# A change to a kernel

A Trainium2 kernel in Tile for eight cores. Each change is traced through the code before it is run; then its result is given, and at the end why.

## The inputs

From the reference program:

~~~python
kernel_name = 'mk_seq_preln_d2_jaxref_r8_d6b3ec'
~~~

The reference program's inputs, by name, type and shape, before any split over the cores:

~~~text
L0_attn_x: bfloat16 [2, 1024, 128]
L0_attn_Wq: bfloat16 [16, 64, 128]
L0_attn_bq: bfloat16 [16, 64]
L0_attn_Wk: bfloat16 [16, 64, 128]
L0_attn_bk: bfloat16 [16, 64]
L0_attn_Wv: bfloat16 [16, 64, 128]
L0_attn_bv: bfloat16 [16, 64]
L0_attn_proj: bfloat16 [1024, 128]
L0_ffn_W: bfloat16 [128, 128]
L0_ffn_Wp: bfloat16 [32, 128]
L0_ffn_bp: bfloat16 [32]
L0_ffn_sim: bfloat16 [32, 4]
L0_ffn_temp: bfloat16 [1]
L0_ffn_Wd0: bfloat16 [1, 128]
L0_ffn_Wu0: bfloat16 [128, 1]
L0_ffn_Wd1: bfloat16 [2, 128]
L0_ffn_Wu1: bfloat16 [128, 2]
L0_ffn_Wd2: bfloat16 [4, 128]
L0_ffn_Wu2: bfloat16 [128, 4]
L0_ffn_Wd3: bfloat16 [8, 128]
L0_ffn_Wu3: bfloat16 [128, 8]
L1_attn_W_k: bfloat16 [128, 128]
L1_attn_W_v: bfloat16 [128, 128]
L1_attn_W_o: bfloat16 [128, 128]
L1_ffn_Wr1: bfloat16 [128, 32]
L1_ffn_br1: bfloat16 [32]
L1_ffn_Wr2: bfloat16 [32, 8]
L1_ffn_br2: bfloat16 [8]
L1_ffn_Ws1: bfloat16 [128, 512]
L1_ffn_bs1: bfloat16 [512]
L1_ffn_Ws2: bfloat16 [512, 128]
L1_ffn_bs2: bfloat16 [128]
L1_ffn_We1: bfloat16 [8, 128, 512]
L1_ffn_be1: bfloat16 [8, 512]
L1_ffn_We2: bfloat16 [8, 512, 128]
L1_ffn_be2: bfloat16 [8, 128]
~~~

## The kernel

This version passes the check below. Parts that the changes do not touch are left out, as marked.

~~~python
import numpy as np
from contextlib import ExitStack
import concourse.bass as bass
from concourse import mybir
from concourse.masks import make_identity
F32 = mybir.dt.float32
BF16 = mybir.dt.bfloat16
F16 = mybir.dt.float16
ACTF = mybir.ActivationFunctionType
ALU = mybir.AluOpType
AX = mybir.AxisListType
EPS = 1e-5
GROUPS = [list(range(8))]
def input_shard_spec():
    heads = ("core_b", "hbm")
    return {
        "L0_attn_x": ("core_a", None, None),
        "L0_attn_Wq": (heads, None, None),
        "L0_attn_Wk": (heads, None, None),
        "L0_attn_Wv": (heads, None, None),
        "L0_attn_bq": (heads, None),
        "L0_attn_bv": (heads, None),
    }
class _Once:
    def __init__(self, pool):
        self.pool, self.tiles = pool, {}
    def tile(self, shape, dt, name):
        if name not in self.tiles:
            self.tiles[name] = self.pool.tile(shape, dt, name=name)
        return self.tiles[name]
def kernel(tc, ins, outs):
    with ExitStack() as ctx:
        _kernel(ctx, tc, ins, outs)
def _kernel(ctx, tc, ins, outs):
    nc = tc.nc
    out = outs[0]
    sb = _Once(ctx.enter_context(tc.tile_pool(name="sb", bufs=1)))
    psS = ctx.enter_context(tc.tile_pool(name="psS", bufs=2, space=bass.MemoryType.PSUM))
    psZ = ctx.enter_context(tc.tile_pool(name="psZ", bufs=1, space=bass.MemoryType.PSUM))
    psM = ctx.enter_context(tc.tile_pool(name="psM", bufs=2, space=bass.MemoryType.PSUM))
    pP = ctx.enter_context(tc.tile_pool(name="pP", bufs=6))
    nc.scalar.preload_act_table_set("natural_log_exp_and_others")
    def after(inst, earlier):
        tc.add_manual_dep(inst.ins, earlier.ins.name,
                          mybir.DependencyInfo(mybir.DependencyClass.NoSync, mybir.DependencyReason.DATA), reason="order")
    def sps(shape, dt=F32):
        return psS.tile(shape, dt, name="s_ps", tag="s")
    def mps(shape, dt=F32):
        return psM.tile(shape, dt, name="m_ps", tag="m")
    x = ins["L0_attn_x"]
    xb = sb.tile([128, 8, 128], BF16, name="xb")
# ... lines 52 to 54 left out
    pj = sb.tile([128, 16, 128], BF16, name="pj")
    wqkv = sb.tile([128, 3, 2, 128], BF16, name="wqkv")
    for i, nme in enumerate(("Wq", "Wk", "Wv")):
        nc.sync.dma_start(out=wqkv[:, i], in_=ins["L0_attn_" + nme][:, :, :].rearrange("(a two) d e -> (two d) a e", two=2))
    bqT = sb.tile([128, 2], BF16, name="bqT")
    with nc.allow_non_contiguous_dma(reason="small"):
        nc.sync.dma_start(out=bqT[:], in_=ins["L0_attn_bq"][:, :].rearrange("(a two) d -> (two d) a", two=2))
    bvT = sb.tile([128, 2], BF16, name="bvT")
# ... lines 63 to 65 left out
    wb1 = sb.tile([128, 128], BF16, name="wb1")
    nc.sync.dma_start(out=wb1[:], in_=ins["L0_ffn_W"][:, :])
    wb2 = sb.tile([64, 128], BF16, name="wb2")
    wu = sb.tile([128, 32], BF16, name="wu")
# ... lines 70 to 72 left out
    ident = sb.tile([128, 128], BF16, name="ident")
    make_identity(nc, ident[:])
    identh = sb.tile([128, 128], F16, name="identh")
# ... lines 76 to 80 left out
    sim = sb.tile([32, 4], BF16, name="sim")
    bp = sb.tile([32, 1], BF16, name="bp")
    temp = sb.tile([32, 1], BF16, name="temp")
    bpb = sb.tile([128, 32], BF16, name="bpb")
# ... lines 85 to 91 left out
    xo = sb.tile([128, 2, 128], BF16, name="xo")
    xov = x[0, bass.ds((pid_sp % 4) * 256, 256), :].rearrange("(h u) d -> h u d", h=4)
    for j in range(2):
        for a in range(2):
            nc.sync.dma_start(out=xo[64 * j + 32 * a:64 * j + 32 * a + 32, 0, :], in_=xov[2 * a + j, 0:32])
            for m in range(2):
                r0 = 64 * m + 32 * j + 16 * a
                nc.sync.dma_start(out=xo[r0:r0 + 16, 1, :], in_=xov[2 * a + j, 32 + 16 * m:48 + 16 * m])
    wc = sb.tile([128, 3, 128], BF16, name="wc")
    for i, nme in enumerate(("L1_attn_W_k", "L1_attn_W_v", "L1_attn_W_o")):
        nc.sync.dma_start(out=wc[:, i, :], in_=ins[nme][:, :])
    wkc = sb.tile([16, 128], BF16, name="wkc")
    nc.sync.dma_start(out=wkc[:], in_=ins["L1_attn_W_k"][bass.ds(pid_sp * 16, 16), :])
    w1 = sb.tile([128, 9, 512], BF16, name="w1")
    w1b = sb.tile([128, 9, 512], BF16, name="w1b")
    w2 = sb.tile([128, 9, 4, 128], BF16, name="w2")
# ... lines 108 to 111 left out
    wr1 = sb.tile([128, 32], BF16, name="wr1")
    wr1b = sb.tile([128, 32], BF16, name="wr1b")
    nc.sync.dma_start(out=wr1[:], in_=ins["L1_ffn_Wr1"][:, :])
    nc.sync.dma_start(out=wr1b[:], in_=ins["L1_ffn_Wr1"][127, :].partition_broadcast(128))
    wr2 = sb.tile([33, 8], BF16, name="wr2")
    nc.sync.dma_start(out=wr2[0:32, :], in_=ins["L1_ffn_Wr2"][:, :])
    nc.sync.dma_start(out=wr2[32:33, :], in_=ins["L1_ffn_br2"][:].unsqueeze(0))
    b2 = sb.tile([9, 128], BF16, name="b2")
# ... lines 120 to 123 left out
    nmask = sb.tile([128, 128], BF16, name="nmask")
# ... lines 125 to 127 left out
    epsc = sb.tile([128, 1], F32, name="epsc")
    nc.vector.memset(epsc[:], EPS)
    V = sb.tile([128, 8, 4, 65], F16, name="V")
    nc.gpsimd.memset(V[:, :, :, 64:65], 1.0)
    bdm = sb.tile([128, 128], BF16, name="bdm")
# ... lines 133 to 138 left out
    ones32 = sb.tile([32, 32], F32, name="ones32")
    nc.gpsimd.memset(ones32[:], 1.0)
    KA = sb.tile([128, 32, 32], BF16, name="KA")
    QA = sb.tile([128, 32, 32], BF16, name="QA")
    KT = sb.tile([128, 1024], BF16, name="KT")
    QTz = [sb.tile([128, 1024], BF16, name=f"QTz{g}") for g in range(4)]
# ... lines 145 to 150 left out
    perm = sb.tile([128, 2, 256], F32, name="perm")
    nc.gpsimd.memset(perm[:], 0.0)
    permv = perm[:].rearrange("p k (a j u) -> p k j a u", a=2, j=2)
    for j in range(2):
        nc.gpsimd.tensor_copy(out=permv[:, 0, j, :, 0:32], in_=ident[:, 64 * j:64 * j + 64].rearrange("p (a u) -> p a u", a=2))
        for m in range(2):
            nc.gpsimd.tensor_copy(out=permv[:, 1, j, :, 32 + 16 * m:48 + 16 * m],
                                  in_=ident[:, 64 * m + 32 * j:64 * m + 32 * j + 32].rearrange("p (a u) -> p a u", a=2))
    def rstd_act(rs, var):
        nc.scalar.activation(rs, var, ACTF.Ln, bias=epsc[:])
        return nc.scalar.activation(rs, rs, ACTF.Exp, scale=-0.5)
    rs_exp = [None, None]
    xn = sb.tile([128, 8, 128], F16, name="xn")
    xnT = sb.tile([128, 1024], F16, name="xnT")
    A16 = sb.tile([128, 2, 2, 128], F16, name="A16")
    cb = sb.tile([128, 2, 2], F32, name="cb")
    wvT = sb.tile([128, 256], BF16, name="wvT")
    qT = [sb.tile([128, 1024], F16, name=f"qT{h}") for h in range(4)]
    x1 = [sb.tile([128, 128], F32, name=f"x1_{k}") for k in range(2)]
    zn = [sb.tile([128, 8, 2, 64], F16, name=f"zn{a}") for a in range(2)]
    bvf = sb.tile([128, 2], F32, name="bvf")
    nc.gpsimd.tensor_copy(out=bvf[:], in_=bvT[:])
    zs2 = [sb.tile([128, n], F16, name=f"zs{m}") for m, n in enumerate((1024, 512, 512))]
    dens = sb.tile([128, 4, 8], F32, name="dens")
    warm = sb.tile([128, 512], BF16, name="warm")
    nc.vector.memset(warm[:], 0.0)
    w_ps = psZ.tile([128, 512], F32, name="w_ps", tag="z1")
# ... lines 178 to 180 left out
    def a_ln(q):
        st = sb.tile([128, 4, 6], F32, name=f"stA{q}")
        mv = sb.tile([128, 4, 2], F32, name=f"mvA{q}")
        rs = sb.tile([128, 4], F32, name=f"rsA{q}")
        nm = sb.tile([128, 4], F32, name=f"nmA{q}")
# ... lines 186 to 201 left out
    def a_transpose(q):
        t_ps = mps([128, 512], F16)
        for k in range(4):
            nc.tensor.transpose(t_ps[:, 128 * k:128 * (k + 1)], xn[:, 4 * q + k, :], identh[:])
        if q == 0:
            xT0[0] = nc.vector.tensor_copy(out=xnT[:, 0:512], in_=t_ps[:])
        else:
            nc.scalar.copy(out=xnT[:, 512:1024], in_=t_ps[:])
# ... lines 210 to 223 left out
    def a_wv():
        wv_ps = mps([128, 256], BF16)
        for a in range(2):
            nc.tensor.transpose(wv_ps[:, 128 * a:128 * a + 128], wqkv[:, 2, a, :], ident[:])
        nc.vector.tensor_copy(out=wvT[:], in_=wv_ps[:])
    def make_q(h, o, act):
        q_ps = mps([128, 512])
        sl = slice(512 * o, 512 * o + 512)
        nc.tensor.matmul(q_ps[:], lhsT=A16[:, h % 2, h // 2, :], rhs=xnT[:, sl], start=True, stop=True)
        c = cb[:, h % 2, h // 2:h // 2 + 1]
        if act:
            nc.scalar.activation(qT[h][:, sl], q_ps[:], ACTF.Identity, bias=c)
        else:
            nc.vector.tensor_scalar(out=qT[h][:, sl], in0=q_ps[:], scalar1=c, scalar2=None, op0=ALU.add)
    def make_v(k2):
        v_ps = mps([128, 2, 256])
        for o in range(2):
            nc.tensor.matmul(v_ps[:, o, :], lhsT=xnT[:, 256 * k2 + 128 * o:256 * k2 + 128 * o + 128], rhs=wvT[:],
                             start=True, stop=True)
        dst = V[:, 2 * k2:2 * k2 + 2, :, 0:64]
        src = v_ps[:].rearrange("p o (h d) -> p o h d", h=4)
        if k2 % 2 == 0:
            nc.scalar.copy(out=dst, in_=src)
        else:
            nc.vector.tensor_copy(out=dst, in_=src)
    NB = [(0, 4), (4, 2), (6, 2)]
    CH = [(0, slice(0, 128)), (1, slice(0, 64)), (1, slice(64, 128))]
    PIECES = [[[(0, 0, 4, 0), (1, 1, 4, 512), (3, 3, 4, 896)], [(2, 2, 4, 0)]],
              [[(i, 4, 6, 256 * i) for i in range(4)], [(4, 4, 6, 0), (5, 5, 6, 256)]],
              [[(i, 6, 8, 256 * i) for i in range(4)], [(4, 6, 8, 0), (5, 6, 8, 256), (6, 6, 8, 512), (7, 7, 8, 768)]]]
    safe = [False]
    identf = sb.tile([128, 128], F32, name="identf")
    mxs = sb.tile([128, 32], F32, name="mxs")
    nmx = sb.tile([32, 128], F32, name="nmx")
# ... lines 258 to 269 left out
        t_ps = mps([32, 128])
        nc.tensor.matmul(t_ps[:], lhsT=mxs[:], rhs=identf[:], start=True, stop=True)
        nc.vector.tensor_scalar(out=nmx[:], in0=t_ps[:], scalar1=-1.0, scalar2=None, op0=ALU.mult)
    def scores(h, pieces):
        s_ps = sps([128, 1024])
        for i, lo, hi, o in pieces:
            nc.tensor.matmul(s_ps[:, o:o + 128 * (hi - lo)], lhsT=xnT[:, 128 * i:128 * i + 128],
                             rhs=qT[h][:, 128 * lo:128 * hi], start=True, stop=(i != lo), skip_group_check=True)
            if i == lo:
                nc.tensor.matmul(s_ps[:, o:o + 128], lhsT=ident[:], rhs=nmask[:], start=False, stop=True, skip_group_check=True)
            if safe[0]:
                for blk in range(lo, hi):
                    row = 8 * h + blk
                    nc.tensor.matmul(s_ps[:, o + 128 * (blk - lo):o + 128 * (blk - lo) + 128],
                                     lhsT=identf[0:32, row:row + 1].to_broadcast([32, 128]), rhs=nmx[:],
                                     start=False, stop=True, skip_group_check=True)
        used = max(o + 128 * (hi - lo) for _, lo, hi, o in pieces)
        p_sb = pP.tile([128, 1024], BF16, name="p_sb", tag="p")
        nc.scalar.activation(p_sb[:, 0:used], s_ps[:, 0:used], ACTF.Exp, scale=0.125)
        return p_sb
    def pv(m, h, part, p_sb, z):
        first = part == 0
        b0 = NB[m][0]
        for i, lo, hi, o in PIECES[m][part]:
            for sblk in range(hi - 1, lo - 1, -1):
                nc.tensor.matmul(z[:, sblk - b0, :], lhsT=p_sb[:, o + 128 * (sblk - lo):o + 128 * (sblk - lo) + 128],
                                 rhs=V[:, i, h, :], start=first, stop=False, skip_group_check=True)
                first = False
    def znorm(m, h, z):
        b0, nb = NB[m]
        d = dens[:, h, b0:b0 + nb]
        nc.vector.tensor_copy(out=d, in_=z[:, 0:nb, 64])
        rd = pP.tile([128, 4], F32, name="rd", tag="rd")
        nc.vector.reciprocal(out=rd[:, 0:nb], in_=d)
        nc.vector.tensor_tensor(out=zn[h // 2][:, b0:b0 + nb, h % 2, :], in0=z[:, 0:nb, 0:64],
                                in1=rd[:, 0:nb].unsqueeze(2).to_broadcast([128, nb, 64]), op=ALU.mult)
    def ztrans(m, a):
        b0, nb = NB[m]
        t_ps = mps([128, 512], F16)
        for k in range(nb):
            nc.tensor.transpose(t_ps[:, 128 * k:128 * k + 128], zn[a][:, b0 + k].rearrange("p j d -> p (j d)"), identh[:])
        w = 128 * nb
        nc.vector.tensor_scalar(out=zs2[m][:, w * a:w * a + w], in0=t_ps[:, 0:w], scalar1=bvf[:, a:a + 1], scalar2=None, op0=ALU.add)
    def proj(m):
        k, r = CH[m]
        n = (r.stop - r.start) // 2
        o2 = sps([128, 2, 512])
        o_ps = [o2[:, j, 0:128] for j in range(2)]
        rows = [slice(r.start + n * j, r.start + n * j + n) for j in range(2)]
        for j16 in range(16):
            for j in range(2):
                q = slice(64 * j, 64 * j + 64)
                nc.tensor.matmul(o_ps[j][rows[j], :], lhsT=zs2[m][q, j16::16], rhs=pj[q, j16, :],
                                 start=(j16 == 0), stop=(j16 == 15), tile_position=(64 * j, rows[j].start))
        for j in range(2):
            nc.vector.scalar_tensor_tensor(out=x1[k][rows[j], :], in0=o_ps[j][rows[j], :], scalar=0.125, in1=xo[rows[j], k, :],
                                           op0=ALU.mult, op1=ALU.add)
    RB = 196
    rhsB = sb.tile([128, RB], F16, name="rhsB")
    biasB = sb.tile([128, 36], F32, name="biasB")
    wuT = sb.tile([32, 128], BF16, name="wuT")
    wcT = sb.tile([128, 3, 128], BF16, name="wcT")
    G = sb.tile([128, 128], BF16, name="G")
    wkcT = sb.tile([128, 16], BF16, name="wkcT")
    def prep_weights():
        simf = sb.tile([32, 4], F32, name="simf")
        sq = sb.tile([32, 4], F32, name="simsq")
# ... lines 337 to 340 left out
        nrm = sb.tile([32, 4], F32, name="nrm")
# ... lines 342 to 344 left out
        sc = sb.tile([32, 1], F32, name="sc")
        nc.gpsimd.tensor_scalar(out=sc[:], in0=temp[:], scalar1=float(np.log(1.0 / 0.01)), scalar2=None, op0=ALU.min)
        nc.scalar.activation(sc[:], sc[:], ACTF.Exp)
        bp128 = sb.tile([32, 128], BF16, name="bp128")
        nc.gpsimd.tensor_copy(out=bp128[:], in_=bp[:].to_broadcast([32, 128]))
        simn = sb.tile([32, 4], F16, name="simn")
# ... lines 351 to 371 left out
    def prep_c():
        c_ps = mps([128, 400], BF16)
        for i in range(3):
            nc.tensor.transpose(c_ps[:, 128 * i:128 * i + 128], wc[:, i, :], ident[:])
        nc.tensor.transpose(c_ps[:, 384:400], wkc[:], ident[0:16, 0:16])
        nc.vector.tensor_copy(out=wcT[:].rearrange("p a b -> p (a b)"), in_=c_ps[:, 0:384])
        nc.vector.tensor_copy(out=wkcT[:], in_=c_ps[:, 384:400])
        yield
        g_ps = mps([128, 128])
        nc.tensor.matmul(g_ps[:], lhsT=wcT[:, 1, :], rhs=wcT[:, 0, :], start=True, stop=True)
        mg = sb.tile([128, 128], BF16, name="mg")
        nc.vector.scalar_tensor_tensor(out=mg[:], in0=g_ps[:], scalar=float(1.0 / np.sqrt(8.0)), in1=bdm[:],
                                       op0=ALU.mult, op1=ALU.mult)
        yield
        g2_ps = mps([128, 128])
        nc.tensor.matmul(g2_ps[:], lhsT=mg[:], rhs=wcT[:, 2, :], start=True, stop=True)
        nc.vector.tensor_copy(out=G[:], in_=g2_ps[:])
    def prep_ffn():
        subs = [nc.gpsimd.tensor_tensor(out=wr1[:], in0=wr1[:], in1=wr1b[:], op=ALU.subtract)]
        nc.sync.dma_start(out=wr1[127:128, :], in_=ins["L1_ffn_br1"][:].unsqueeze(0))
        for e in range(9):
            subs.append(nc.gpsimd.tensor_tensor(out=w1[:, e, :], in0=w1[:, e, :], in1=w1b[:, e, :], op=ALU.subtract))
        for sub in subs:
            tc.add_manual_dep(sub.ins, qa_copy[0].ins.name,
                              mybir.DependencyInfo(mybir.DependencyClass.NoSync, mybir.DependencyReason.DATA), reason="late")
        nc.sync.dma_start(out=w1[127:128, 0:8, :], in_=ins["L1_ffn_be1"][:, :].unsqueeze(0))
        nc.sync.dma_start(out=w1[127:128, 8, :], in_=ins["L1_ffn_bs1"][:].unsqueeze(0))
    x2 = sb.tile([128, 2, 128], F32, name="x2")
    x2nT = [sb.tile([128, 128 if m == 0 else 64], BF16, name=f"x2nT{m}") for m in range(3)]
    every = [sb.tile([128, 8, 128 if m == 0 else 64], BF16, name=f"every{m}") for m in range(3)]
    def lnorm(src, dst, r, tag):
        st = sb.tile([128, 6], F32, name=f"st_{tag}")
        mv = sb.tile([128, 2], F32, name=f"mv_{tag}")
        rs = sb.tile([128, 1], F32, name=f"rs_{tag}")
        nc.vector.bn_stats(out=st[r], in_=src)
        nc.vector.bn_aggr(out=mv[r], in_=st[r])
        nc.scalar.activation(rs[r], mv[r, 1:2], ACTF.Ln, bias=epsc[r])
        nc.scalar.activation(rs[r], rs[r], ACTF.Exp, scale=-0.5)
        nc.vector.tensor_scalar(out=dst, in0=src, scalar1=mv[r, 0:1], scalar2=rs[r], op0=ALU.subtract, op1=ALU.mult)
    def stage_b(m):
        k, r = CH[m]
        n = r.stop - r.start
        xk = x1[k]
        x1n = sb.tile([128, 128], F16, name=f"x1n{m}")
        lnorm(xk[r], x1n[r], r, f"b{m}")
        yield
        yield
        t_ps = mps([128, 128], F16)
        nc.tensor.transpose(t_ps[:, 0:n], x1n[r], identh[r, r])
        x1nT = sb.tile([128, 128], F16, name=f"x1nT{m}")
        nc.vector.tensor_copy(out=x1nT[:, 0:n], in_=t_ps[:, 0:n])
        yield
        b_ps = mps([128, RB])
        nc.tensor.matmul(b_ps[r], lhsT=x1nT[:, 0:n], rhs=rhsB[:], start=True, stop=True)
        pr = sb.tile([128, 36], F32, name=f"pr{m}")
        nc.vector.tensor_tensor(out=pr[r], in0=b_ps[r, 128:164], in1=biasB[r], op=ALU.add)
        psq = sb.tile([128, 32], F32, name=f"psq{m}")
        pn = sb.tile([128, 1], F32, name=f"pn{m}")
        nc.scalar.activation(psq[r], pr[r, 0:32], ACTF.Square, accum_out=pn[r])
        mx = sb.tile([128, 1], F32, name=f"mxb{m}")
        nc.vector.tensor_reduce(out=mx[r], in_=pr[r, 32:36], axis=AX.X, op=ALU.max)
        lg = sb.tile([128, 4], F32, name=f"lg{m}")
        nc.vector.tensor_scalar(out=lg[r], in0=pr[r, 32:36], scalar1=mx[r], scalar2=None, op0=ALU.subtract)
        gate = sb.tile([128, 4], F32, name=f"gate{m}")
        nc.vector.tensor_scalar(out=gate[r], in0=lg[r], scalar1=0.0, scalar2=None, op0=ALU.is_ge)
        hd = sb.tile([128, 32], BF16, name=f"hd{m}")
        nc.vector.tensor_tensor(out=hd[r].rearrange("p (g r) -> p g r", g=4),
                                in0=b_ps[r, 164:196].rearrange("p (g r) -> p g r", g=4),
                                in1=gate[r].unsqueeze(2).to_broadcast([n, 4, 8]), op=ALU.mult)
        nc.vector.tensor_scalar(out=pn[r], in0=pn[r], scalar1=1e-24, scalar2=None, op0=ALU.max)
        nc.scalar.activation(pn[r], pn[r], ACTF.Ln)
        nc.scalar.activation(pn[r], pn[r], ACTF.Exp, scale=-0.5)
        ex = sb.tile([128, 4], F32, name=f"ex{m}")
        se = sb.tile([128, 1], F32, name=f"se{m}")
        nc.scalar.activation(ex[r], lg[r], ACTF.Exp, scale=pn[r], accum_out=se[r])
        nc.vector.tensor_tensor(out=xk[r], in0=xk[r], in1=b_ps[r, 0:128], op=ALU.add)
        yield
        h_ps = mps([32, 128], BF16)
        hdT = sb.tile([32, 128], BF16, name=f"hdT{m}")
        nc.tensor.transpose(h_ps[:, 0:n], hd[r], ident[r, r])
        nc.vector.tensor_copy(out=hdT[:, 0:n], in_=h_ps[:, 0:n])
        yield
        l_ps = mps([128, 128])
        nc.tensor.matmul(l_ps[r], lhsT=hdT[:, 0:n], rhs=wuT[:], start=True, stop=True)
        nc.vector.reciprocal(out=se[r], in_=se[r])
        nc.vector.scalar_tensor_tensor(out=x2[r, k, :], in0=l_ps[r], scalar=se[r], in1=xk[r], op0=ALU.mult, op1=ALU.add)
        x2n = sb.tile([128, 128], BF16, name=f"x2n{m}")
        lnorm(x2[r, k, :], x2n[r], r, f"c{m}")
        yield
        yield
        t2_ps = mps([128, 128], BF16)
        nc.tensor.transpose(t2_ps[:, 0:n], x2n[r], ident[r, r])
        nc.vector.tensor_copy(out=x2nT[m][:], in_=t2_ps[:, 0:n])
        with tc.collective(replica_groups=GROUPS, shared_outs=[every[m][:]], sems=1) as cc:
            (recv,) = cc.sems
            inc = cc.remote_dma_broadcast_einops(every[m][:], x2nT[m][:], remote_sem=recv, repeat="R p f -> S p R f")
            cc.wait_inc(recv, inc, acquire=[every[m][:]])
        yield
    qa_copy = [None]
    def c_prep(m):
        b0, nb = NB[m]
        q_ps = mps([128, 4, 2, 16])
        for c in range(nb):
            for b in range(2):
                src = every[0][:, 4 * b + c, :] if m == 0 else every[m][:, 4 * b + 2 * c:4 * b + 2 * c + 2, :].rearrange("p r f -> p (r f)")
                nc.tensor.matmul(q_ps[:, c, b, :], lhsT=src, rhs=wkcT[:], start=True, stop=True)
        KAf = KA[:, 4 * b0:4 * (b0 + nb)]
        QAf = QA[:, 4 * b0:4 * (b0 + nb)]
        nc.vector.tensor_copy(out=KAf[:, :, 0:8], in_=q_ps[:, 0:nb].rearrange("p c b (h k) -> p (c b h) k", h=2))
        qa_copy[0] = nc.gpsimd.tensor_copy(out=QAf[:, :, 0:8], in_=KAf[:, :, 0:8])
        sqt = sb.tile([128, 16, 8], F32, name=f"sqt{m}")[:, 0:4 * nb]
        nc.vector.tensor_tensor(out=sqt, in0=KAf[:, :, 0:8], in1=KAf[:, :, 0:8], op=ALU.mult)
        ssq = sb.tile([128, 16], F32, name=f"ssq{m}")[:, 0:4 * nb]
        nc.vector.tensor_reduce(out=ssq, in_=sqt, axis=AX.X, op=ALU.add)
        nc.vector.tensor_scalar(out=KAf[:, :, 8], in0=ssq, scalar1=-0.5, scalar2=None, op0=ALU.mult)
        nc.vector.scalar_tensor_tensor(out=KAf[:, :, 9], in0=ssq, scalar=-0.5, in1=KAf[:, :, 8],
                                       op0=ALU.mult, op1=ALU.subtract)
        nc.vector.tensor_copy(out=QAf[:, :, 10:12], in_=KAf[:, :, 8:10])
        yield
        yield
        t_ps = sps([128, 2, 1024], BF16)
        for c in range(nb):
            nc.tensor.transpose(t_ps[:, 0, 128 * c:128 * c + 128], KAf[:, 4 * c:4 * c + 4].rearrange("p g k -> p (g k)"), ident[:])
            nc.tensor.transpose(t_ps[:, 1, 128 * c:128 * c + 128], QAf[:, 4 * c:4 * c + 4].rearrange("p g k -> p (g k)"), ident[:])
        w = 128 * nb
        sl = slice(128 * b0, 128 * b0 + w)
        nc.scalar.copy(out=KT[:, sl], in_=t_ps[:, 0, 0:w])
        for g in range(4):
            r = slice(32 * g, 32 * g + 32)
            if g < 3:
                nc.vector.tensor_copy(out=QTz[g][r, sl], in_=t_ps[r, 1, 0:w])
            else:
                nc.scalar.copy(out=QTz[g][r, sl], in_=t_ps[r, 1, 0:w])
        ready[m] = True
        yield
    csc = float(2.0 / np.sqrt(8.0))
    cx = [None, None]
    def c_exp(pieces):
        s_ps = sps([128, 1024])
        for g, i, lo, hi, o in pieces:
            nc.tensor.matmul(s_ps[:, o:o + 128 * (hi - lo)], lhsT=KT[:, 128 * i:128 * i + 128],
                             rhs=QTz[g][:, 128 * lo:128 * hi], start=True, stop=True)
        used = max(o + 128 * (hi - lo) for _, _, lo, hi, o in pieces)
        e = pP.tile([128, 1024], BF16, name="e_sb", tag="e", bufs=12)
        nc.scalar.activation(e[:, 0:used], s_ps[:, 0:used], ACTF.Exp, scale=csc)
        return e
    def pvmm(g, kblk, lo, hi, rhs, start=False):
        r = slice(32 * g, 32 * g + 32)
        t = cx[lo // 4]
        lo4 = lo % 4
        nc.tensor.matmul(t[r, 128 * lo4:128 * (lo4 + hi - lo)], lhsT=KA[:, 4 * kblk + g, :], rhs=rhs,
                         start=start, stop=False, skip_group_check=True, tile_position=(0, 32 * g))
    def transposes(e, cols, dst):
        t_ps = mps([128, 1024], BF16)
        for m, o in enumerate(cols):
            nc.tensor.transpose(t_ps[:, 128 * m:128 * m + 128], e[:, o:o + 128], ident[:])
        nc.vector.tensor_copy(out=dst, in_=t_ps[:, 0:128 * len(cols)])
    clock = [0]
    due = []
    sides = []
    def side_step():
        for gen in list(sides):
            try:
                next(gen)
            except StopIteration:
                sides.remove(gen)
    def tick():
        for item in [d for d in due if d[0] <= clock[0]]:
            due.remove(item)
            item[1]()
        side_step()
        clock[0] += 1
    def later(lag, fn):
        due.append((clock[0] + lag, fn))
        due.sort(key=lambda d: d[0])
    ready = [False] * 3
    def need(m):
        while not ready[m]:
            tick()
    def triangle4():
        need(0)
        es, ets = {}, {}
        for g in range(4):
            es[g] = c_exp([(g, 0, 0, 4, 0), (g, 1, 1, 4, 512), (g, 3, 3, 4, 896)])
            ets[g] = pP.tile([128, 1024], BF16, name="et_sb", tag="et", bufs=8)
            later(2, lambda g=g: transposes(es[g], [128, 256, 640, 384, 768], ets[g][:, 0:640]))
            tick()
        e2 = c_exp([(g, 2, 2, 4, 256 * g) for g in range(4)])
        et2 = pP.tile([128, 1024], BF16, name="et_sb", tag="et", bufs=8)
        later(2, lambda: transposes(e2, [128, 384, 640, 896], et2[:, 0:512]))
        def up():
            for i, lo, o in ((0, 0, 0), (1, 1, 512), (3, 3, 896)):
                for g in range(4):
                    pvmm(g, i, lo, 4, es[g][:, o:o + 128 * (4 - lo)], start=(i == 0))
            for g in range(4):
                pvmm(g, 2, 2, 4, e2[:, 256 * g:256 * g + 256])
        def low():
            for j, lo, hi, o in ((1, 0, 1, 0), (2, 0, 2, 128), (3, 0, 2, 384)):
                for g in range(4):
                    pvmm(g, j, lo, hi, ets[g][:, o:o + 128 * (hi - lo)])
            for g in range(4):
                pvmm(g, 3, 2, 3, et2[:, 128 * g:128 * g + 128])
        later(2, up)
        later(3, low)
        tick()
    def rect4(b0, first):
        need(b0 // 2 - 1)
        es, ets = {}, {}
        for g in range(4):
            es[g] = c_exp([(g, i, b0, b0 + 2, 256 * i) for i in range(4)])
            ets[g] = pP.tile([128, 1024], BF16, name="et_sb", tag="et", bufs=8)
            later(2, lambda g=g: transposes(es[g], [256 * i + 128 * j for j in range(2) for i in range(4)], ets[g][:]))
            if g < 3:
                tick()
        def up():
            for i in range(4):
                for g in range(4):
                    pvmm(g, i, b0, b0 + 2, es[g][:, 256 * i:256 * i + 256], start=(first and i == 0))
        def low():
            for j in range(2):
                for g in range(4):
                    pvmm(g, b0 + j, 0, 4, ets[g][:, 512 * j:512 * j + 512])
        later(2, up)
        later(3, low)
        tick()
    def rect2():
        es, ets = {}, {}
        for a in range(2):
            es[a] = c_exp([(2 * a + gg, 4 + i, 6, 8, 512 * gg + 256 * i) for gg in range(2) for i in range(2)])
            ets[a] = pP.tile([128, 1024], BF16, name="et_sb", tag="et", bufs=8)
            later(2, lambda a=a: transposes(es[a], [512 * gg + 256 * i + 128 * j for gg in range(2) for j in range(2) for i in range(2)],
                                            ets[a][:]))
            if a == 0:
                tick()
        def up():
            for i in range(2):
                for g in range(4):
                    pvmm(g, 4 + i, 6, 8, es[g // 2][:, 512 * (g % 2) + 256 * i:512 * (g % 2) + 256 * i + 256])
        def low():
            for j in range(2):
                for g in range(4):
                    o = 512 * (g % 2) + 256 * j
                    pvmm(g, 6 + j, 4, 6, ets[g // 2][:, o:o + 256])
        later(2, up)
        later(3, low)
        tick()
    def triangle2(b0):
        e1 = c_exp([(g, b0, b0, b0 + 2, 256 * g) for g in range(4)])
        et = pP.tile([128, 1024], BF16, name="et_sb", tag="et", bufs=8)
        later(2, lambda: transposes(e1, [128 + 256 * g for g in range(4)], et[:, 0:512]))
        tick()
        e2 = c_exp([(g, b0 + 1, b0 + 1, b0 + 2, 128 * g) for g in range(4)])
        def up():
            for g in range(4):
                pvmm(g, b0, b0, b0 + 2, e1[:, 256 * g:256 * g + 256])
            for g in range(4):
                pvmm(g, b0 + 1, b0 + 1, b0 + 2, e2[:, 128 * g:128 * g + 128])
            for g in range(4):
                pvmm(g, b0 + 1, b0, b0 + 1, et[:, 128 * g:128 * g + 128])
        later(2, up)
        tick()
    def chunk_gen(m):
        yield
        proj(m)
        yield from stage_b(m)
        for _ in range(3):
            yield
        yield from c_prep(m)
    def ztrans_gen(m, h):
        ztrans(m, h // 2)
        if h == 3:
            sides.append(chunk_gen(m))
        yield
    pend = []
    def flush():
        m, h, part, p_sb, z = pend.pop(0)
        pv(m, h, part, p_sb, z)
        if part == 1:
            znorm(m, h, z)
            if h % 2 == 1:
                sides.append(ztrans_gen(m, h))
    extra = {
# ... lines 654 to 659 left out
        (0, 3, 0): [lambda: make_v(2), lambda: make_q(1, 1, False)],
        (1, 0, 0): [lambda: make_q(2, 1, True)],
        (1, 0, 1): [lambda: make_q(3, 1, False)],
        (1, 2, 0): [lambda: make_v(3)],
        (1, 3, 0): [lambda: sides.append(prep_c())],
    }
    okt = sb.tile([128, 32], F32, name="okt")
    okm = sb.tile([128, 1], F32, name="okm")
    okc = sb.tile([128, 1], BF16, name="okc")
    ones1 = sb.tile([128, 1], BF16, name="ones1")
    nc.gpsimd.memset(ones1[:], 1.0)
    flag = sb.tile([1, 1], mybir.dt.int32, name="flag")
    def unsafe_check():
        if safe[0]:
            return
        dv = dens[:].rearrange("p h k -> p (h k)")
        nc.vector.tensor_scalar(out=okt[:], in0=dv, scalar1=1e-26, scalar2=None, op0=ALU.is_ge)
        nc.vector.scalar_tensor_tensor(out=okt[:], in0=dv, scalar=1e34, in1=okt[:], op0=ALU.is_le, op1=ALU.mult)
        nc.vector.tensor_reduce(out=okm[:], in_=okt[:], axis=AX.X, op=ALU.min)
    def make_flag():
        if safe[0]:
            return
        nc.vector.tensor_reduce(out=okc[:], in_=crecv_t[0][:, :, 32], axis=AX.X, op=ALU.min)
        f_ps = mps([1, 1])
        nc.tensor.matmul(f_ps[:], lhsT=okc[:], rhs=ones1[:], start=True, stop=True)
        nc.vector.tensor_scalar(out=flag[:], in0=f_ps[:], scalar1=127.5, scalar2=None, op0=ALU.is_lt)
    crecv_t = [None]
    def front():
        if safe[0]:
            row_max()
        else:
            a_ln(0)
            a_weights()
            a_wv()
            a_transpose(0)
            make_q(0, 0, True)
        for m in range(3):
            for h in range(4):
                z = psZ.tile([128, NB[m][1], 65], F32, name=f"z_ps{h % 2}", tag=f"z{h % 2}")
                for part in range(2):
                    p_sb = scores(h, PIECES[m][part])
                    if len(pend) >= 2:
                        flush()
                    pend.append((m, h, part, p_sb, z))
                    if not safe[0]:
                        for fn in extra.get((m, h, part), []):
                            fn()
                    tick()
        flush()
        tick()
        flush()
        unsafe_check()
        cx[0] = psZ.tile([128, 512], F32, name="cx0", tag="z0")
        cx[1] = psZ.tile([128, 512], F32, name="cx1", tag="z1")
        triangle4()
        rect4(4, True)
        triangle2(4)
        rect4(6, False)
        if not safe[0]:
            prep_ffn()
        rect2()
        triangle2(6)
        while due:
            tick()
    def back():
        csend = sb.tile([128, 8, 33], BF16, name="csend")
        crecv = sb.tile([128, 8, 33], BF16, name="crecv")
        csv = csend[:, :, 0:32].rearrange("p (b c) (f h k) -> p b c f h k", b=2, f=2, h=2)
        for f in range(2):
            ctxT = sb.tile([128, 512], BF16, name=f"ctxT{f}")
            if f == 0:
                nc.vector.tensor_copy(out=ctxT[:], in_=cx[f][:])
            else:
                last_copy = nc.scalar.copy(out=ctxT[:].rearrange("p (c h u) -> p h c u", h=2, c=4),
                                           in_=cx[f][:].rearrange("p (h c u) -> p h c u", h=2, c=4))
# ... lines 735 to 738 left out
            rden = sb.tile([128, 4, 4], F32, name=f"rden{f}")
# ... lines 740 to 748 left out
        x3 = sb.tile([128, 2, 128], F32, name="x3")
        x3nT = sb.tile([128, 256], BF16, name="x3nT")
        wgt = sb.tile([128, 2, 9], F32, name="wgt")
        y = sb.tile([128, 2, 128], F32, name="y")
        crc = sb.tile([128, 2, 8, 16], BF16, name="crc")
# ... lines 754 to 757 left out
        ctb = sb.tile([128, 256], BF16, name="ctb")
        nc.vector.tensor_copy(out=ctb[:], in_=ct_ps[:])
        ao_ps = mps([128, 2, 128])
        t_ps = mps([128, 256], BF16)
        x3n = sb.tile([128, 2, 128], BF16, name="x3n")
# ... lines 763 to 765 left out
        st = sb.tile([128, 2, 6], F32, name="st_d")
        mv = sb.tile([128, 2, 2], F32, name="mv_d")
        rs = sb.tile([128, 2], F32, name="rs_d")
# ... lines 769 to 778 left out
        for k in range(2):
            nc.tensor.transpose(t_ps[:, 128 * k:128 * (k + 1)], x3n[:, k, :], ident[:])
        tokv = x3nT[:].rearrange("p (a j u) -> p j a u", a=2, j=2)
        nc.vector.tensor_copy(out=tokv[:, :, :, 0:32], in_=t_ps[:, 0:128].rearrange("p (j a u) -> p j a u", j=2, a=2))
        for m in range(2):
            nc.vector.tensor_copy(out=tokv[:, :, :, 32 + 16 * m:48 + 16 * m],
                                  in_=t_ps[:, 128 + 64 * m:192 + 64 * m].rearrange("p (j a u) -> p j a u", j=2, a=2))
        def ffn_in(e):
            h_ps = sps([128, 4, 256])
            w1v = w1[:, e, :].rearrange("p (i k) -> p k i", k=4)
            for k in range(4):
                nc.tensor.matmul(h_ps[:, k, :], lhsT=w1v[:, k, :], rhs=x3nT[:], start=True, stop=True)
            hs = pP.tile([128, 4, 256], BF16, name="hs", tag="hs", bufs=4)
            nc.scalar.activation(hs[:], h_ps[:], ACTF.Silu)
            return hs
        def ffn_out(e, hs):
            if e % 4 < 2:
                ye_ps = psZ.tile([128, 2, 128], F32, name="ye_ps", tag=f"z{e % 2}")
            else:
                ye_ps = mps([128, 2, 128])
            for t in range(2):
                for k in range(4):
                    nc.tensor.matmul(ye_ps[:, t, :], lhsT=hs[:, k, t::2], rhs=w2[:, e, k, :],
                                     start=(k == 0), stop=(k == 3))
            for t in range(2):
                nc.vector.scalar_tensor_tensor(out=y[:, t, :], in0=ye_ps[:, t, :], scalar=wgt[:, t, e:e + 1],
                                               in1=y[:, t, :], op0=ALU.mult, op1=ALU.add)
        r_ps = mps([32, 256])
        nc.tensor.matmul(r_ps[:], lhsT=wr1[:], rhs=x3nT[:], start=True, stop=True)
        r1T = sb.tile([33, 256], BF16, name="r1T")
# ... lines 809 to 813 left out
        mx = sb.tile([128, 2], F32, name="mxd")
        nc.vector.tensor_reduce(out=mx[:], in_=g_ps[:], axis=AX.X, op=ALU.max)
        ge = sb.tile([128, 2, 8], F32, name="ge")
        nc.vector.tensor_tensor(out=ge[:], in0=g_ps[:], in1=mx[:].unsqueeze(2).to_broadcast([128, 2, 8]), op=ALU.subtract)
        th = sb.tile([128, 2, 8], F32, name="thd")
# ... lines 819 to 822 left out
        top = sb.tile([128, 2, 8], F32, name="top8")
        for k in range(2):
            nc.vector.max(out=top[:, k, :], in_=ge[:, k, :])
        sg = sb.tile([128, 2], F32, name="sgd")
        nc.vector.tensor_reduce(out=sg[:], in_=ge[:], axis=AX.X, op=ALU.add)
        nc.vector.reciprocal(out=sg[:], in_=sg[:])
        df = sb.tile([128, 2], F32, name="dfd")
        ww = sb.tile([128, 2, 2], F32, name="wwd")
# ... lines 831 to 835 left out
        for k in range(2):
            tmp = sb.tile([128, 8], F32, name=f"tmpw{k}")
# ... lines 838 to 842 left out
        wgb = sb.tile([128, 2, 9], BF16, name="wgb")
# ... lines 844 to 847 left out
        wgT = sb.tile([9, 2, 128], BF16, name="wgT")
# ... lines 849 to 863 left out
        yb = sb.tile([128, 2, 128], BF16, name="yb")
        nc.vector.tensor_copy(out=yb[:], in_=y[:])
        fin = sb.tile([128, 8, 2, 128], BF16, name="fin")
# ... lines 867 to 877 left out
    with tc.If(redo == 1, preferred_fallthrough_block=False):
        safe[0] = True
        ready[:] = [False] * 3
# ... lines 881 to 884 left out
~~~

## The check

Each version is built for the chip and then run in the instruction-level simulator with its race detector on. The run must end, and the outputs must be finite and agree with the reference within bounds. A version can fail by a data race, a semaphore race, a deadlock, NaN or inf, wrong values, a read of memory that it has not written, or a refusal by the build. The simulator fills memory that was never written with NaN and refuses most reads of bytes that still belong to an earlier tile. Tile gives a tile its slot at its first write; tiles of one tag take their slots in the order in which the code first writes them, while other ready work may be reordered; a deadlock over slots is found when the kernel is built.

## Change 1, to the kernel above

~~~diff
--- before.py
+++ after.py
@@ -93,10 +93,8 @@
     xov = x[0, bass.ds((pid_sp % 4) * 256, 256), :].rearrange("(h u) d -> h u d", h=4)
     for j in range(2):
         for a in range(2):
-            nc.sync.dma_start(out=xo[64 * j + 32 * a:64 * j + 32 * a + 32, 0, :], in_=xov[2 * a + j, 0:32])
-            for m in range(2):
-                r0 = 64 * m + 32 * j + 16 * a
-                nc.sync.dma_start(out=xo[r0:r0 + 16, 1, :], in_=xov[2 * a + j, 32 + 16 * m:48 + 16 * m])
+            nc.sync.dma_start(out=xo[64 * j + 32 * a:64 * j + 32 * a + 32, :, :],
+                              in_=xov[2 * a + j].rearrange("(k u) d -> u k d", k=2))
     wc = sb.tile([128, 3, 128], BF16, name="wc")
     for i, nme in enumerate(("L1_attn_W_k", "L1_attn_W_v", "L1_attn_W_o")):
         nc.sync.dma_start(out=wc[:, i, :], in_=ins[nme][:, :])
@@ -152,10 +150,9 @@
     nc.gpsimd.memset(perm[:], 0.0)
     permv = perm[:].rearrange("p k (a j u) -> p k j a u", a=2, j=2)
     for j in range(2):
-        nc.gpsimd.tensor_copy(out=permv[:, 0, j, :, 0:32], in_=ident[:, 64 * j:64 * j + 64].rearrange("p (a u) -> p a u", a=2))
-        for m in range(2):
-            nc.gpsimd.tensor_copy(out=permv[:, 1, j, :, 32 + 16 * m:48 + 16 * m],
-                                  in_=ident[:, 64 * m + 32 * j:64 * m + 32 * j + 32].rearrange("p (a u) -> p a u", a=2))
+        for k in range(2):
+            nc.gpsimd.tensor_copy(out=permv[:, k, j, :, 32 * k:32 * k + 32],
+                                  in_=ident[:, 64 * j:64 * j + 64].rearrange("p (a u) -> p a u", a=2))
     def rstd_act(rs, var):
         nc.scalar.activation(rs, var, ACTF.Ln, bias=epsc[:])
         return nc.scalar.activation(rs, rs, ACTF.Exp, scale=-0.5)
@@ -170,7 +167,7 @@
     zn = [sb.tile([128, 8, 2, 64], F16, name=f"zn{a}") for a in range(2)]
     bvf = sb.tile([128, 2], F32, name="bvf")
     nc.gpsimd.tensor_copy(out=bvf[:], in_=bvT[:])
-    zs2 = [sb.tile([128, n], F16, name=f"zs{m}") for m, n in enumerate((1024, 512, 512))]
+    zs2 = [sb.tile([128, n], F16, name=f"zs{m}") for m, n in enumerate((1024, 1024))]
     dens = sb.tile([128, 4, 8], F32, name="dens")
     warm = sb.tile([128, 512], BF16, name="warm")
     nc.vector.memset(warm[:], 0.0)
@@ -246,11 +243,11 @@
             nc.scalar.copy(out=dst, in_=src)
         else:
             nc.vector.tensor_copy(out=dst, in_=src)
-    NB = [(0, 4), (4, 2), (6, 2)]
-    CH = [(0, slice(0, 128)), (1, slice(0, 64)), (1, slice(64, 128))]
+    NB = [(0, 4), (4, 4)]
+    CH = [(0, slice(0, 128)), (1, slice(0, 128))]
     PIECES = [[[(0, 0, 4, 0), (1, 1, 4, 512), (3, 3, 4, 896)], [(2, 2, 4, 0)]],
-              [[(i, 4, 6, 256 * i) for i in range(4)], [(4, 4, 6, 0), (5, 5, 6, 256)]],
-              [[(i, 6, 8, 256 * i) for i in range(4)], [(4, 6, 8, 0), (5, 6, 8, 256), (6, 6, 8, 512), (7, 7, 8, 768)]]]
+              [[(0, 4, 8, 0), (1, 4, 8, 512)], [(2, 4, 8, 0), (3, 4, 8, 512)],
+               [(4, 4, 8, 0), (5, 5, 8, 512), (7, 7, 8, 896)], [(6, 6, 8, 0)]]]
     safe = [False]
     identf = sb.tile([128, 128], F32, name="identf")
     mxs = sb.tile([128, 32], F32, name="mxs")
@@ -397,8 +394,8 @@
         nc.sync.dma_start(out=w1[127:128, 0:8, :], in_=ins["L1_ffn_be1"][:, :].unsqueeze(0))
         nc.sync.dma_start(out=w1[127:128, 8, :], in_=ins["L1_ffn_bs1"][:].unsqueeze(0))
     x2 = sb.tile([128, 2, 128], F32, name="x2")
-    x2nT = [sb.tile([128, 128 if m == 0 else 64], BF16, name=f"x2nT{m}") for m in range(3)]
-    every = [sb.tile([128, 8, 128 if m == 0 else 64], BF16, name=f"every{m}") for m in range(3)]
+    x2nT = [sb.tile([128, 128], BF16, name=f"x2nT{m}") for m in range(2)]
+    every = [sb.tile([128, 8, 128], BF16, name=f"every{m}") for m in range(2)]
     def lnorm(src, dst, r, tag):
         st = sb.tile([128, 6], F32, name=f"st_{tag}")
         mv = sb.tile([128, 2], F32, name=f"mv_{tag}")
@@ -408,6 +405,8 @@
         nc.scalar.activation(rs[r], mv[r, 1:2], ACTF.Ln, bias=epsc[r])
         nc.scalar.activation(rs[r], rs[r], ACTF.Exp, scale=-0.5)
         nc.vector.tensor_scalar(out=dst, in0=src, scalar1=mv[r, 0:1], scalar2=rs[r], op0=ALU.subtract, op1=ALU.mult)
+    def bps(m, shape, dt=F32):
+        return mps(shape, dt) if m == 0 else psZ.tile(shape, dt, name="b_ps", tag="z1")
     def stage_b(m):
         k, r = CH[m]
         n = r.stop - r.start
@@ -416,12 +415,12 @@
         lnorm(xk[r], x1n[r], r, f"b{m}")
         yield
         yield
-        t_ps = mps([128, 128], F16)
+        t_ps = bps(m, [128, 128], F16)
         nc.tensor.transpose(t_ps[:, 0:n], x1n[r], identh[r, r])
         x1nT = sb.tile([128, 128], F16, name=f"x1nT{m}")
         nc.vector.tensor_copy(out=x1nT[:, 0:n], in_=t_ps[:, 0:n])
         yield
-        b_ps = mps([128, RB])
+        b_ps = bps(m, [128, RB])
         nc.tensor.matmul(b_ps[r], lhsT=x1nT[:, 0:n], rhs=rhsB[:], start=True, stop=True)
         pr = sb.tile([128, 36], F32, name=f"pr{m}")
         nc.vector.tensor_tensor(out=pr[r], in0=b_ps[r, 128:164], in1=biasB[r], op=ALU.add)
@@ -446,12 +445,12 @@
         nc.scalar.activation(ex[r], lg[r], ACTF.Exp, scale=pn[r], accum_out=se[r])
         nc.vector.tensor_tensor(out=xk[r], in0=xk[r], in1=b_ps[r, 0:128], op=ALU.add)
         yield
-        h_ps = mps([32, 128], BF16)
+        h_ps = bps(m, [32, 128], BF16)
         hdT = sb.tile([32, 128], BF16, name=f"hdT{m}")
         nc.tensor.transpose(h_ps[:, 0:n], hd[r], ident[r, r])
         nc.vector.tensor_copy(out=hdT[:, 0:n], in_=h_ps[:, 0:n])
         yield
-        l_ps = mps([128, 128])
+        l_ps = bps(m, [128, 128])
         nc.tensor.matmul(l_ps[r], lhsT=hdT[:, 0:n], rhs=wuT[:], start=True, stop=True)
         nc.vector.reciprocal(out=se[r], in_=se[r])
         nc.vector.scalar_tensor_tensor(out=x2[r, k, :], in0=l_ps[r], scalar=se[r], in1=xk[r], op0=ALU.mult, op1=ALU.add)
@@ -459,7 +458,7 @@
         lnorm(x2[r, k, :], x2n[r], r, f"c{m}")
         yield
         yield
-        t2_ps = mps([128, 128], BF16)
+        t2_ps = bps(m, [128, 128], BF16)
         nc.tensor.transpose(t2_ps[:, 0:n], x2n[r], ident[r, r])
         nc.vector.tensor_copy(out=x2nT[m][:], in_=t2_ps[:, 0:n])
         with tc.collective(replica_groups=GROUPS, shared_outs=[every[m][:]], sems=1) as cc:
@@ -473,8 +472,7 @@
         q_ps = mps([128, 4, 2, 16])
         for c in range(nb):
             for b in range(2):
-                src = every[0][:, 4 * b + c, :] if m == 0 else every[m][:, 4 * b + 2 * c:4 * b + 2 * c + 2, :].rearrange("p r f -> p (r f)")
-                nc.tensor.matmul(q_ps[:, c, b, :], lhsT=src, rhs=wkcT[:], start=True, stop=True)
+                nc.tensor.matmul(q_ps[:, c, b, :], lhsT=every[m][:, 4 * b + c, :], rhs=wkcT[:], start=True, stop=True)
         KAf = KA[:, 4 * b0:4 * (b0 + nb)]
         QAf = QA[:, 4 * b0:4 * (b0 + nb)]
         nc.vector.tensor_copy(out=KAf[:, :, 0:8], in_=q_ps[:, 0:nb].rearrange("p c b (h k) -> p (c b h) k", h=2))
@@ -544,96 +542,61 @@
     def later(lag, fn):
         due.append((clock[0] + lag, fn))
         due.sort(key=lambda d: d[0])
-    ready = [False] * 3
+    ready = [False] * 2
     def need(m):
         while not ready[m]:
             tick()
-    def triangle4():
-        need(0)
+    def triangle4(b0):
+        need(b0 // 4)
         es, ets = {}, {}
         for g in range(4):
-            es[g] = c_exp([(g, 0, 0, 4, 0), (g, 1, 1, 4, 512), (g, 3, 3, 4, 896)])
+            es[g] = c_exp([(g, b0, b0, b0 + 4, 0), (g, b0 + 1, b0 + 1, b0 + 4, 512), (g, b0 + 3, b0 + 3, b0 + 4, 896)])
             ets[g] = pP.tile([128, 1024], BF16, name="et_sb", tag="et", bufs=8)
             later(2, lambda g=g: transposes(es[g], [128, 256, 640, 384, 768], ets[g][:, 0:640]))
             tick()
-        e2 = c_exp([(g, 2, 2, 4, 256 * g) for g in range(4)])
+        e2 = c_exp([(g, b0 + 2, b0 + 2, b0 + 4, 256 * g) for g in range(4)])
         et2 = pP.tile([128, 1024], BF16, name="et_sb", tag="et", bufs=8)
         later(2, lambda: transposes(e2, [128, 384, 640, 896], et2[:, 0:512]))
         def up():
-            for i, lo, o in ((0, 0, 0), (1, 1, 512), (3, 3, 896)):
+            for i, o in ((0, 0), (1, 512), (3, 896)):
                 for g in range(4):
-                    pvmm(g, i, lo, 4, es[g][:, o:o + 128 * (4 - lo)], start=(i == 0))
+                    pvmm(g, b0 + i, b0 + i, b0 + 4, es[g][:, o:o + 128 * (4 - i)], start=(b0 == 0 and i == 0))
             for g in range(4):
-                pvmm(g, 2, 2, 4, e2[:, 256 * g:256 * g + 256])
+                pvmm(g, b0 + 2, b0 + 2, b0 + 4, e2[:, 256 * g:256 * g + 256])
         def low():
-            for j, lo, hi, o in ((1, 0, 1, 0), (2, 0, 2, 128), (3, 0, 2, 384)):
+            for j, hi, o in ((1, 1, 0), (2, 2, 128), (3, 2, 384)):
                 for g in range(4):
-                    pvmm(g, j, lo, hi, ets[g][:, o:o + 128 * (hi - lo)])
+                    pvmm(g, b0 + j, b0, b0 + hi, ets[g][:, o:o + 128 * hi])
             for g in range(4):
-                pvmm(g, 3, 2, 3, et2[:, 128 * g:128 * g + 128])
+                pvmm(g, b0 + 3, b0 + 2, b0 + 3, et2[:, 128 * g:128 * g + 128])
         later(2, up)
         later(3, low)
         tick()
-    def rect4(b0, first):
-        need(b0 // 2 - 1)
+    def rect4(i0, first):
+        need(1)
         es, ets = {}, {}
         for g in range(4):
-            es[g] = c_exp([(g, i, b0, b0 + 2, 256 * i) for i in range(4)])
+            es[g] = c_exp([(g, i0 + i, 4, 8, 512 * i) for i in range(2)])
             ets[g] = pP.tile([128, 1024], BF16, name="et_sb", tag="et", bufs=8)
-            later(2, lambda g=g: transposes(es[g], [256 * i + 128 * j for j in range(2) for i in range(4)], ets[g][:]))
+            later(2, lambda g=g: transposes(es[g], [512 * i + 128 * j for j in range(4) for i in range(2)], ets[g][:]))
             if g < 3:
-                tick()
-        def up():
-            for i in range(4):
-                for g in range(4):
-                    pvmm(g, i, b0, b0 + 2, es[g][:, 256 * i:256 * i + 256], start=(first and i == 0))
-        def low():
-            for j in range(2):
-                for g in range(4):
-                    pvmm(g, b0 + j, 0, 4, ets[g][:, 512 * j:512 * j + 512])
-        later(2, up)
-        later(3, low)
-        tick()
-    def rect2():
-        es, ets = {}, {}
-        for a in range(2):
-            es[a] = c_exp([(2 * a + gg, 4 + i, 6, 8, 512 * gg + 256 * i) for gg in range(2) for i in range(2)])
-            ets[a] = pP.tile([128, 1024], BF16, name="et_sb", tag="et", bufs=8)
-            later(2, lambda a=a: transposes(es[a], [512 * gg + 256 * i + 128 * j for gg in range(2) for j in range(2) for i in range(2)],
-                                            ets[a][:]))
-            if a == 0:
                 tick()
         def up():
             for i in range(2):
                 for g in range(4):
-                    pvmm(g, 4 + i, 6, 8, es[g // 2][:, 512 * (g % 2) + 256 * i:512 * (g % 2) + 256 * i + 256])
+                    pvmm(g, i0 + i, 4, 8, es[g][:, 512 * i:512 * i + 512], start=(first and i == 0))
         def low():
-            for j in range(2):
+            for j in range(4):
                 for g in range(4):
-                    o = 512 * (g % 2) + 256 * j
-                    pvmm(g, 6 + j, 4, 6, ets[g // 2][:, o:o + 256])
+                    pvmm(g, 4 + j, i0, i0 + 2, ets[g][:, 256 * j:256 * j + 256])
         later(2, up)
         later(3, low)
         tick()
-    def triangle2(b0):
-        e1 = c_exp([(g, b0, b0, b0 + 2, 256 * g) for g in range(4)])
-        et = pP.tile([128, 1024], BF16, name="et_sb", tag="et", bufs=8)
-        later(2, lambda: transposes(e1, [128 + 256 * g for g in range(4)], et[:, 0:512]))
-        tick()
-        e2 = c_exp([(g, b0 + 1, b0 + 1, b0 + 2, 128 * g) for g in range(4)])
-        def up():
-            for g in range(4):
-                pvmm(g, b0, b0, b0 + 2, e1[:, 256 * g:256 * g + 256])
-            for g in range(4):
-                pvmm(g, b0 + 1, b0 + 1, b0 + 2, e2[:, 128 * g:128 * g + 128])
-            for g in range(4):
-                pvmm(g, b0 + 1, b0, b0 + 1, et[:, 128 * g:128 * g + 128])
-        later(2, up)
-        tick()
     def chunk_gen(m):
         yield
         proj(m)
         yield from stage_b(m)
+        sent[m] = True
         for _ in range(3):
             yield
         yield from c_prep(m)
@@ -643,10 +606,11 @@
             sides.append(chunk_gen(m))
         yield
     pend = []
+    sent = [False] * 2
     def flush():
         m, h, part, p_sb, z = pend.pop(0)
         pv(m, h, part, p_sb, z)
-        if part == 1:
+        if part == len(PIECES[m]) - 1:
             znorm(m, h, z)
             if h % 2 == 1:
                 sides.append(ztrans_gen(m, h))
@@ -660,8 +624,8 @@
         (0, 3, 0): [lambda: make_v(2), lambda: make_q(1, 1, False)],
         (1, 0, 0): [lambda: make_q(2, 1, True)],
         (1, 0, 1): [lambda: make_q(3, 1, False)],
-        (1, 2, 0): [lambda: make_v(3)],
-        (1, 3, 0): [lambda: sides.append(prep_c())],
+        (0, 3, 1): [lambda: make_v(3)],
+        (1, 2, 0): [lambda: sides.append(prep_c())],
     }
     okt = sb.tile([128, 32], F32, name="okt")
     okm = sb.tile([128, 1], F32, name="okm")
@@ -693,10 +657,10 @@
             a_wv()
             a_transpose(0)
             make_q(0, 0, True)
-        for m in range(3):
+        for m in range(2):
             for h in range(4):
                 z = psZ.tile([128, NB[m][1], 65], F32, name=f"z_ps{h % 2}", tag=f"z{h % 2}")
-                for part in range(2):
+                for part in range(len(PIECES[m])):
                     p_sb = scores(h, PIECES[m][part])
                     if len(pend) >= 2:
                         flush()
@@ -709,16 +673,16 @@
         tick()
         flush()
         unsafe_check()
+        while not sent[1]:
+            side_step()
         cx[0] = psZ.tile([128, 512], F32, name="cx0", tag="z0")
         cx[1] = psZ.tile([128, 512], F32, name="cx1", tag="z1")
-        triangle4()
-        rect4(4, True)
-        triangle2(4)
-        rect4(6, False)
+        triangle4(0)
+        rect4(0, True)
+        rect4(2, False)
         if not safe[0]:
             prep_ffn()
-        rect2()
-        triangle2(6)
+        triangle4(4)
         while due:
             tick()
     def back():
@@ -730,8 +694,7 @@
             if f == 0:
                 nc.vector.tensor_copy(out=ctxT[:], in_=cx[f][:])
             else:
-                last_copy = nc.scalar.copy(out=ctxT[:].rearrange("p (c h u) -> p h c u", h=2, c=4),
-                                           in_=cx[f][:].rearrange("p (h c u) -> p h c u", h=2, c=4))
+                nc.scalar.copy(out=ctxT[:], in_=cx[f][:])
             cn_ps = mps([128, 4, 128], BF16)
             for c in range(4):
                 nc.tensor.transpose(cn_ps[:, c, :], ctxT[:, 128 * c:128 * c + 128], ident[:])
@@ -779,10 +742,9 @@
         for k in range(2):
             nc.tensor.transpose(t_ps[:, 128 * k:128 * (k + 1)], x3n[:, k, :], ident[:])
         tokv = x3nT[:].rearrange("p (a j u) -> p j a u", a=2, j=2)
-        nc.vector.tensor_copy(out=tokv[:, :, :, 0:32], in_=t_ps[:, 0:128].rearrange("p (j a u) -> p j a u", j=2, a=2))
-        for m in range(2):
-            nc.vector.tensor_copy(out=tokv[:, :, :, 32 + 16 * m:48 + 16 * m],
-                                  in_=t_ps[:, 128 + 64 * m:192 + 64 * m].rearrange("p (j a u) -> p j a u", j=2, a=2))
+        for k in range(2):
+            nc.vector.tensor_copy(out=tokv[:, :, :, 32 * k:32 * k + 32],
+                                  in_=t_ps[:, 128 * k:128 * k + 128].rearrange("p (j a u) -> p j a u", j=2, a=2))
         def ffn_in(e):
             h_ps = sps([128, 4, 256])
             w1v = w1[:, e, :].rearrange("p (i k) -> p k i", k=4)
@@ -877,7 +839,8 @@
     redo = nc.values_load(flag[0:1, 0:1], min_val=0, max_val=1)
     with tc.If(redo == 1, preferred_fallthrough_block=False):
         safe[0] = True
-        ready[:] = [False] * 3
+        ready[:] = [False] * 2
+        sent[:] = [False] * 2
         nc.scalar.preload_act_table_set("natural_log_exp_and_others")
         front()
         back()
~~~

### Trace

1. Hunks in order.
- `xo`: 12 DMAs become 4.
- `perm`: 6 copies become 4.
- `zs2`: two tiles of 1024.
- `NB`, `CH`, `PIECES`: two chunks, the second with four parts.
- `x2nT`, `every`: two full-size tiles each.
- `bps`: sends chunk 1's stage_b PSUM tiles to psZ tag z1.
- `c_prep`: one index form.
- `ready`: two entries. `triangle4(b0)` and `rect4(i0, first)` are rewritten; rect2 and triangle2 go.
- `sent` is added, along with the flush condition, the extra keys, the front loop and a drain before `cx`.
- `back`: a plain copy of cx[1], without the name `last_copy`.
- `tokv`: two copies. The redo branch resets `sent`.

2. Is the row map consistent? `xo[64j+32a+u, k]` takes `xov[2a+j]` row 32k+u. In proj(1), n=64 and `zs2[1][q, j16::16]` has 1024/16 = 64 columns. Column 512a+16u+j16 gives row 32a+u in half j, with token 512+16u+j16, which is row 32+u of the head. This matches k=1. `permv[:, k, j, :, 32k:32k+32]` and `tokv` send column 64j+32a+u of block k to 128a+64j+32k+u. Each `permv` pair has shape [128,2,32]. All 256 columns are covered once.

3. Scores for m=1. Part 0 has (0,4,8,0) and (1,4,8,512): two matmuls of 512 fp32, one bank each. Part 2 has widths 512, 384 and 128 at 0, 512 and 896. The mask add for block 5 comes before the start of block 7 in that bank, so clearing the bits harms no open sum. Part 3 is (6,6,8,0), 256 wide. Keys 0 to 3 reach queries 4 to 7, and keys 4 to 7 reach themselves upward: the causal set is complete.

4. PV: z is [128,4,65], 1040 bytes, one bank. `first = part == 0` gives start only at i=0, sblk=7. The other slices then find clear bits and overwrite, and later parts add. `part == len(PIECES[m]) - 1` runs znorm once per head. At most three p_sb tiles live in six slots.

5. Are inputs ready? Iterations are numbered 0..7 for m=0 and 8+4h+part for m=1. make_v(3) runs at 7. V block 7 is first read when entry 10 is flushed, at iteration 12. make_q(2,1) at 8 and make_q(3,1) at 9 precede their reads at 16 and 20. Some m=0 extras are left out; the printed make_v(2) at (0,3,0) is unchanged, and no printed key repeats.

6. Does prep_c still precede c_prep(0)? Entry 7 is flushed at iteration 9 and chunk_gen(0) is appended in that tick. Tick 10 reaches its first yield, 11 proj and lnorm, 13 the transpose, 14 b_ps, 15 h_ps, 16 l_ps, 18 the broadcast, 19 sets sent[0], 22 starts c_prep(0). prep_c is appended at iteration 16, so `wkcT` is written at tick 16. ready[0] is set at tick 24, the tick between the final flushes.

7. Can tag z1, with one slot, deadlock or be overrun? chunk_gen(1) is appended only from ztrans_gen(1,3), after the last z tile, so the z1 order is z(1,3), t_ps, b_ps, h_ps, l_ps, t2_ps, cx[1]. Each is copied or consumed before the next is written: the last b_ps reader is the `xk` add, ahead of h_ps; l_ps is read by the x2 update, ahead of t2_ps. `while not sent[1]: side_step()` places all of these before cx[1] is made. The loop ends, since the last flush added the generator and `sent[m] = True` follows stage_b. `due` is empty then, so skipping the clock loses nothing. PSUM stays at 4 + 2 + 2 banks.

8. Collective and c_prep(1): x2nT[1] is [128,128] and every[1] is [128,8,128], fully written. c_prep reads rank 4b+c, 128 columns, after `cc.wait_inc`. q_ps needs [128,4,2,16] and nb=4 fills it. KAf is 16:32. The send does not depend on anything behind q_ps, so the wait closes no cycle.

9. triangle4(0): up writes cx[0] with start for i=0 across 512 columns in each quadrant. ets order is i0j1, i0j2, i1j2, i0j3, i1j3 at 0..512; low reads (1, width 128, 0), (2, 256, 128), (3, 256, 384). With b0=4, `lo % 4` gives the same offsets in cx[1], and start is False because b0 is not 0.

10. rect4(0, True): e holds key i at 512i. Up writes pvmm(g,0,4,8) with start, the first write of cx[1], all 512 columns, four quadrants. Transposed columns 512i+128j go to 256j+128i; low reads 256j, width 256, into query blocks i0, i0+1. For i0=2 this is cx[0][256:512]. Every off-diagonal pair is covered in both directions. t_ps is 1024 bf16, one bank.

11. Slots of `e` (12) and `et` (8). Take triangle ticks 0 to 4: up is due at 6, low at 7. rect4(0) makes e at 5 to 8, up due 10, low 11. About nine e tiles live at most. The et tile due at 7 comes after low in the stable sort. For `e` and `et`, waiting ticks in need(1) only drain `due`. No first write waits on a reader that comes later.

12. prep_ffn: `qa_copy[0]` is c_prep(1)'s copy, already made because rect4(0) needed chunk 1. The edge points backward.

13. back: cx[1] columns are now 128c+p, rank c's rows of chunk 1, as for f=0, so the plain copy is right. `last_copy` loses its assignment. No printed line reads it; some lines of back are left out, and no verdict can rest on them.

14. Redo: `ready` and `sent` are reset in place. The generators have finished or have only their trailing yield left. safe[0] skips prep_c and prep_ffn, whose tiles persist. row_max is partly left out and untouched. Safe adds for piece 5 still come before piece 7's start.

15. SBUF: every and zs2 keep their totals, and per-chunk small tiles shrink. No growth arises.

16. No fault follows from the printed lines. The riskiest new access is stage_b(1) in the single z1 slot ahead of cx[1], closed by `while not sent[1]: side_step()`. Remaining doubt lies with an unseen use of `last_copy`. A pass is forecast.

Verdict before the run: it passes the check (chance of passing: 80 in 100).

### Result

The version passed the check.

## Why change 1 passed

A near version read memory that it had not written, or went out of bounds:

~~~text
concourse.bass_interp.WorkerFailure: Worker process crashed during simulation: 1 (exit code 1), 2 (exit code 1), 3 (exit code 1), 4 (exit code 1), 5 (exit code 1), 6 (exit code 1), 7 (exit code 1), 8 (exit code 1)
Worker 1 raised RuntimeError: Attempt to read data for sbuf tensor V_193 (id: 32) accessed memory that's partially uninitialized
(The other workers' errors are in this exception's `raised`, and on stderr.)
~~~

From that version to this one:

~~~diff
--- before.py
+++ after.py
@@ -625,6 +625,6 @@
         (1, 0, 0): [lambda: make_q(2, 1, True)],
         (1, 0, 1): [lambda: make_q(3, 1, False)],
-        (1, 2, 0): [lambda: make_v(3)],
-        (1, 3, 0): [lambda: sides.append(prep_c())],
+        (0, 3, 1): [lambda: make_v(3)],
+        (1, 2, 0): [lambda: sides.append(prep_c())],
     }
     okt = sb.tile([128, 32], F32, name="okt")
~~~

The easiest place to break was the time at which V blocks 6 and 7 are written. With four parts per head in chunk 1, part 3 of head 0 is `(6, 6, 8, 0)` and part 2 contains `(7, 7, 8, 896)`, so `pv` reads `V[:, 7, h, :]` and `V[:, 6, h, :]` already for head 0. The entry for (1, 0, 2) is flushed at (1, 1, 0) and the one for (1, 0, 3) at (1, 1, 1). `make_v(3)` writes V blocks 6 and 7, and `(0, 3, 1): [lambda: make_v(3)]` issues it before any chunk 1 piece is consumed.

The near version kept `(1, 2, 0): [lambda: make_v(3)]`. There the write is traced after head 0's reads in program order, and Tile can only order a read behind a write that was traced earlier. The matmul reads `V` with columns 0 to 63 of those blocks unwritten; only column 64 has the memset of 1.0. The message "sbuf tensor V_193 ... partially uninitialized" fits that: the ones column is written, the rest is not. It names the tensor but not the matmul, so block 7 for head 0 as first reader is likely. In the original kernel these blocks were first read by the third chunk, after (1, 2, 0). The rule comes from the code and the message.

On a chip. No chip run of this version is shown, and a pass in the simulator leaves that open.

The trace in hindsight. The forecast was right. Step 5 decided it: make_v(3) at iteration 7, the flush of (1, 0, 2) at iteration 12, recounted as 8 + 4. The near version's write at (1, 2, 0) would be iteration 16, four later.

Step 6 is right in "Entry 7 is flushed at iteration 9 and chunk_gen(0) is appended in that tick", followed by "Tick 10 reaches its first yield". `side_step` walks `list(sides)`, a copy, so the first yield at tick 10 stands, and ready[0] follows at tick 24: c_prep runs to its first yield at 22, second at 23, ready at 24. That count holds. Step 11's "About nine e tiles live at most" is loose: with its own ticks the most is seven, the triangle's five and two of rect4(0) when up runs at tick 6, and either number fits twelve slots. No step misjudged the check.

Steps 13 and 5 touched left-out lines (`last_copy`, other extras); the pass settles that neither broke the check.

To carry over. When pieces of causal attention are regrouped so that a head reads later key blocks sooner, recompute for each block the iteration of its producer in the `extra` table against the first flush that reads it.
